# A change to a kernel

A Trainium2 kernel in raw Bass. Each change is traced through the code before it is run; then its result is given, and at the end why.

## The inputs

From the reference program:

~~~python
kernel_name = 'mk_audio_tower_d1_tok_audfeat512_r4_f529a3'
~~~

The reference program's inputs, by name, type and shape:

~~~text
x: float32 [8, 750, 23]
L0_tok_W: float32 [128, 115]
L0_tok_b: float32 [128]
L0_tok_gamma: float32 [128]
L0_tok_beta: float32 [128]
L0_attn_W_ih: float32 [256, 128]
L0_attn_W_hh: float32 [256, 256]
L0_attn_b_ih: float32 [256]
L0_attn_b_hh: float32 [256]
L0_attn_W_out: float32 [128, 256]
L0_attn_b_out: float32 [128]
L0_ffn_gate_w: float32 [4, 128]
L0_ffn_thr_w: float32 [1, 128]
L0_ffn_fc1_w: float32 [4, 128, 128]
L0_ffn_lora_A: float32 [4, 128, 16]
L0_ffn_lora_B: float32 [4, 16, 128]
L0_ffn_fc2_w: float32 [4, 128, 128]
~~~

## The kernel

This version passes the check below. Parts that the changes do not touch are left out, as marked.

~~~python
from contextlib import ExitStack
import concourse.bass as bass
from concourse import mybir
ALU = mybir.AluOpType
ACT = mybir.ActivationFunctionType
AX_X = mybir.AxisListType.X
F32 = mybir.dt.float32
F32R = mybir.dt.float32r
I32 = mybir.dt.int32
P = 128
EPS = 1e-5
def audio_tower(nc, x, tok_w, tok_b, tok_gamma, tok_beta, w_ih, w_hh, b_ih, b_hh, w_out, b_out,
                gate_w, thr_w, fc1_w, lora_a, lora_b, fc2_w, out):
    B, T, D = x.shape
    FEAT, PATCH = tok_w.shape
    CONTEXT = PATCH // D
    HID = w_hh.shape[0]
    KH = HID // P
    E, R = lora_a.shape[0], lora_a.shape[2]
    L = T - CONTEXT + 1
    CHUNKS = P // B
    G = 4
    STEPS = -(-L // (CHUNKS * G)) * G
    GROUPS = STEPS // G
    WARM = 20
    LAST = L - (CHUNKS - 1) * STEPS
    W = G * P
# ... lines 28 to 31 left out
    FIRST = GROUPS - WARM // G
    TOL = 2.0 ** -20
    assert KH == 2 and FEAT == P and E * ER == P and GROUPS % 2 == 0 and WARM % G == 0
    assert FULL % 2 == 0 and 0 < CUT < G and 2 * (WARM // G + 1) == GROUPS >= 6
    COLS = (CHUNKS - 1) * B
    with ExitStack() as ctx:
        def sb(name, shape, dt=F32):
            return ctx.enter_context(nc.sbuf_tensor(name, shape, dt))
# ... lines 40 to 45 left out
        wih_raw = sb("wih_raw", [P, KH, P])
        whh_raw = sb("whh_raw", [P, KH, HID])
# ... lines 48 to 50 left out
        gate_raw = sb("gate_raw", [ER, P])
        lorab_raw = sb("lorab_raw", [E * R, P])
        lora_a_sb = sb("lora_a_sb", [P, E, ER])
        tokw_t = sb("tokw_t", [PATCH, P])
        tok_bias = sb("tok_bias", [P, 1])
# ... lines 56 to 61 stand in the diff
        fc1_lo = sb("fc1_lo", [P, E * P], F32R)
        fc2_t = sb("fc2_t", [P, E * P])
        gate_t = sb("gate_t", [P, ER])
        lorab_t = sb("lorab_t", [P, E, ER])
        adapt = sb("adapt", [P, P])
        x_sb = sb("x_sb", [P, (STEPS + CONTEXT - 1) * D])
        x_piece = sb("x_piece", [P, 2, XW])
        patch_t = sb("patch_t", [PATCH, 2, W])
        y_sb = sb("y_sb", [P, GROUPS * W])
# ... lines 71 to 75 left out
        hb = sb("hb", [P, 2, W])
# ... lines 77 to 80 left out
        z_sb = sb("z_sb", [P, 2, W])
        h_tok = sb("h_tok", [P, GROUPS * W])
        a_in = sb("a_in", [P, GROUPS * W])
        state = sb("state", [P, KH, STEPS + 1, P])
        def h2_rows(g):
            return state[:, 0, bass.ds(G * g + 1, G), :]
        def z2_cols(g):
# ... lines 88 to 95 stand in the diff
        g_max = sb("g_max", [P, G])
        g_den = sb("g_den", [P, 2, G])
        g_inv = sb("g_inv", [P, 2, G])
        g_p = sb("g_p", [P, G, E])
        g_w = sb("g_w", [P, G, E])
# ... lines 101 to 105 left out
        w_feat = sb("w_feat", [P, W])
        hidden = sb("hidden", [P, 2, E, W])
        low = sb("low", [P, W])
        o_sb = sb("o_sb", [P, 2, W])
        diff = sb("diff", [P, KH, P])
        agree = sb("agree", [P, 1])
        cmp_col = sb("cmp_col", [P, 4])
        ok_f = sb("ok_f", [1, 1])
        ok_i = sb("ok_i", [1, 1], I32)
        bank = [ctx.enter_context(nc.psum_tensor(f"bank{i}", [P, W], F32)) for i in range(8)]
        names = """ident_zero ident_made x_landed x_landed2 tok_landed vec_landed rnn_landed fc1_landed ffn_landed
# ... lines 117 to 123 stand in the diff
            wf_ready fc1_done hidden_act hidden_dve low_done low_ready mix_done out_ready
            stored0 stored1 stored_cut"""
        S = {n: sem(n) for n in names.split()}
        def wait_past(eng, name, value):
            if not (isinstance(value, int) and value <= 0):
                eng.wait_ge(S[name], value)
        def wait_apart(eng, name, value):
            if not (isinstance(value, int) and value <= 0):
# ... lines 132 to 135 left out
        def group_of(u):
            return (u + FIRST) % GROUPS
        def one(j):
            return slice(j * P, (j + 1) * P)
        rb = [[bank[0], bank[1]], [bank[2], bank[3]]]
# ... lines 141 to 144 left out
        prep = [
            (0, [(tokw_raw[:, :], P, PATCH), (tokb_raw[:, :], 1, P)], [("tok_landed", 2)]),
            (0, [(wih_raw[:, m, :], P, P) for m in range(KH)] + [(vec_raw[:, :], 8, P)],
             [("rnn_landed", 2), ("vec_landed", 5)]),
            (3, [(fc1_raw[:, e, :], P, P) for e in range(E)], [("fc1_landed", 1)]),
            (1, [(whh_raw[:, m, k * P:(k + 1) * P], P, P) for m in range(KH) for k in range(KH)], []),
            (2, [(wout_raw[:, k * P:(k + 1) * P], P, P) for k in range(KH)]
             + [(gate_raw[:, :], ER, P), (lorab_raw[:, :], E * R, P)], [("ffn_landed", 6)]),
            (6, [(fc2_raw[:, e, :], P, P) for e in range(E)], []),
        ]
# ... lines 155 to 160 stand in the diff
            rows = STEPS + CONTEXT - 1
            early = (2 * G + CONTEXT - 1) * D
            def x_rows(a, b):
                sp.dma_start(x_sb[0:COLS, a:b], bass.AP(tensor=x.tensor, offset=a,
                             ap=[[STEPS * D, CHUNKS - 1], [T * D, B], [1, b - a]]))\
# ... lines 166 to 169 left out
            sp.dma_start(x_sb[COLS:P, 0:(LAST + CONTEXT - 1) * D],
                         bass.AP(tensor=x.tensor, offset=(CHUNKS - 1) * STEPS * D,
                                 ap=[[T * D, B], [1, (LAST + CONTEXT - 1) * D]])).then_inc(S["x_landed"], 16)
            x_rows(early, rows * D)
            sp.dma_start(wih_raw[:, :, :], w_ih.rearrange("(m h) i -> h m i", m=KH)).then_inc(S["rnn_landed"], 16)
            sp.dma_start(whh_raw[:, :, :], w_hh.rearrange("(m h) i -> h m i", m=KH)).then_inc(S["rnn_landed"], 16)
            sp.wait_ge(S["vec_zeroed"], 1)
            for r, v in ((4, b_ih), (6, b_hh)):
                sp.dma_start(vec_raw[r:r + 2, :], v.rearrange("(m h) -> m h", m=KH))\
# ... lines 179 to 189 left out
            def store(c0, n_chunks, g, half, steps, name):
                sp.dma_start(
                    bass.AP(tensor=out.tensor, offset=(c0 * STEPS + G * g) * P,
                            ap=[[STEPS * P, n_chunks], [L * P, B], [1, steps * P]]),
                    o_sb[c0 * B:(c0 + n_chunks) * B, half, 0:steps * P]).then_inc(S[name], 16)
            def store_all(n0):
                with sp.Fori(0, FULL // 2) as p:
# ... lines 197 to 205 left out
                with sp.Fori(FULL // 2 + 1, GROUPS // 2) as p:
# ... lines 207 to 218 left out
        def _(pool):
# ... lines 220 to 225 left out
            def piece(g, half):
                nc.gpsimd.tensor_copy(x_piece[:, half, :], x_sb[:, bass.ds(g * (G * D), XW)])\
# ... lines 228 to 231 left out
            with pool.Fori(1, GROUPS // 2) as p:
# ... lines 233 to 240 left out
            def inverse_std(half, ready, n, step, j0=0):
                wait_apart(pool, ready, n + 1)
                nc.gpsimd.tensor_scalar(ln_ve[:, half, j0:], ln_mv[:, half, j0:, 1], EPS, None, ALU.add)\
                    .then_inc(S[step], 1)
                pool.wait_ge(S[step], 2 * n + 1)
                nc.gpsimd.tensor_tensor(ln_rs[:, half, j0:], ln_ve[:, half, j0:], half_neg[:, j0:], ALU.pow)\
                    .then_inc(S[step], 1)
            pool.wait_ge(S["head_step"], HEAD_MOMENTS)
            nc.gpsimd.tensor_scalar(ln_ve[:, 0, 0:1], ln_mv[:, 0, 0:1, 1], EPS, None, ALU.add)\
                .then_inc(S["head_step"], 1)
            pool.wait_ge(S["head_step"], HEAD_VAR)
            nc.gpsimd.tensor_tensor(ln_rs[:, 0, 0:1], ln_ve[:, 0, 0:1], half_neg[:, 0:1], ALU.pow)\
# ... lines 253 to 267 stand in the diff
            for g in range(2, 5):
                z_copy(g, g % 2, g)
            inverse_std(0, "mv2_ready", GROUPS - 2, "ln2_step")
            z_copy(5, 1, 5)
            inverse_std(0, "mv2_ready", GROUPS - 1, "ln2_step")
            with pool.Fori(3, GROUPS // 2) as p:
# ... lines 274 to 277 left out
            with pool.If(ok == 0):
                with pool.Fori(0, GROUPS) as q:
                    inverse_std(0, "mv2_ready", GROUPS + q, "ln2_step")
                with pool.Fori(0, GROUPS // 2) as p:
# ... lines 282 to 285 left out
        def _(act):
            act.dma_start(tokb_raw[:, :], tok_b.rearrange("(a d) -> a d", a=1)).then_inc(S["tok_landed"], 16)
            def copied(dst, src):
                return nc.scalar.activation(dst, src, ACT.Copy)
# ... lines 290 to 292 left out
            with act.Fori(0, GROUPS // 2) as p:
                for half in range(2):
                    act.wait_ge(S["y_done"], 2 * p + half + 1)
                    nc.scalar.activation(y_sb[:, bass.ds((2 * p + half) * W, W)], bank[6 + half][:, :],
                                         ACT.Relu, bias=tok_bias[:, 0:1]).then_inc(S["y_ready"], 1)
            act.wait_ge(S["prep_done"], PREP_IH)
            copied(vecs[:, :], bank[0][:, KH * P:KH * P + 8])
            copied(wih_t[:, :], bank[0][:, 0:KH * P]).then_inc(S["prep_copied"], 1)
            act.wait_ge(S["prep_done"], PREP_FC1)
            copied(fc1_hi[:, :], bank[3][:, :]).then_inc(S["prep_copied"], 1)
            act.wait_ge(S["prep_done"], PREP_HH)
            copied(whh_t[:, :], bank[1][:, :]).then_inc(S["prep_copied"], 1)
            def bn_apply(u, half, j0=0, signal="hb_ready", j1=G):
                if not (isinstance(u, int) and u < 2):
                    act.wait_ge(S["h_done"], u - 1)
                nc.scalar.activation(hb[:, half, j0 * P:j1 * P],
                                     y_sb[:, bass.ds(group_of(u) * W + j0 * P, (j1 - j0) * P)], ACT.Identity,
                                     bias=bn_ab[:, 2:3], scale=bn_ab[:, 0:1]).then_inc(S[signal], 1)
            def keep_rows(u, half, j0=0):
                act.wait_ge(S["h_stats"], u + 1)
                copied(h_tok[:, bass.ds(group_of(u) * W + j0 * P, W - j0 * P)], h_bank[half][:, j0 * P:])\
                    .then_inc(S["h_kept"], 1)
            def keep_normed(u, half, j0=0):
                act.wait_ge(S["z_done"], u + 1)
                copied(a_in[:, bass.ds(group_of(u) * W + j0 * P, W - j0 * P)], z_bank[half][:, j0 * P:])\
                    .then_inc(S["a_ready"], 1)
            act.wait_ge(S["prep_done"], PREP_OUT)
            copied(wout_t[:, :], bank[2][:, 0:KH * P])
            copied(gate_t[:, :], bank[2][:, 2 * P:2 * P + ER])
            copied(lorab_t[:, :, 0:R], bank[2][:, 3 * P:3 * P + E * R].rearrange("p (e r) -> p e r", e=E))\
                .then_inc(S["prep_copied"], 1)
            act.wait_ge(S["prep_done"], PREP_FC2)
            copied(fc2_t[:, :], bank[6][:, :]).then_inc(S["prep_copied"], 1)
            act.wait_ge(S["bn_step"], 4)
            bn_apply(0, 0, signal="head_step", j1=1)
            bn_apply(0, 0, j0=1)
            act.wait_ge(S["prep_done"], len(prep) + 1)
            copied(adapt[:, :], h_bank[1][:, 0:P]).then_inc(S["adapt_done"], 1)
            bn_apply(1, 1)
            act.wait_ge(S["head_step"], HEAD_Z)
            head_cols = slice(FIRST * W, FIRST * W + P)
            copied(h_tok[:, head_cols], head_bank[:, 0:P]).then_inc(S["head_kept"], 1)
            keep_rows(0, 0, j0=1)
            act.wait_ge(S["head_step"], HEAD_BACK)
# ... lines 337 to 367 stand in the diff
                nc.scalar.activation(h_feat[:, :], wo_bank[:, :], ACT.Identity, bias=vecs[:, 2:3])\
                    .then_inc(S["hf_ready"], 1)
# ... lines 370 to 378 stand in the diff
                        if not first or g >= 3:
                            keep_z2(g - 3, g - 3)
                    if j == 2:
                        if first and g == 0:
                            keep_normed(GROUPS - 1, 1)
                        if not first or g >= 1:
# ... lines 385 to 395 stand in the diff
                copied(logit_f[:, :], gate_bank[:, 0:P]).then_inc(S["logit_ready"], 1)
            def unit(n, e, half):
                act.wait_ge(S["fc1_done"], E * n + e + 1)
                wait_past(act, "low_done", n - 1)
                nc.scalar.activation(hidden[:, half, e, :], fc_bank[e % 2][:, :], ACT.Relu)\
                    .then_inc(S["hidden_act"], 1)
            def spread_w(n):
                act.wait_ge(S["w_turned"], n + 1)
                wait_past(act, "low_ready", n)
                copied(w_feat[:, :], w_bank[:, :]).then_inc(S["wf_ready"], 1)
# ... lines 406 to 412 stand in the diff
            def widen_w(n):
                act.wait_ge(S["gate_step"], 10 * n + 10)
                wait_past(act, "w_turned", n)
                for j in range(G):
# ... lines 417 to 434 left out
            def experts(n0, hooks):
                logits(n0 + 1)
                for g in range(4):
                    group(g, n0 + g, g % 2, hook=hooks.get(g))
                with act.Fori(2, GROUPS // 2 - 1) as p:
                    for half in range(2):
# ... lines 441 to 451 stand in the diff
                        3: lambda: keep_z2(GROUPS - 1, GROUPS - 1)})
            act.wait_ge(S["ok_ready"], 1)
            ok = act.value_load(ok_i[0:1, 0:1], min_val=0, max_val=1)
            with act.If(ok == 0):
                with act.Fori(0, GROUPS) as q:
# ... lines 457 to 464 left out
        def _(dve):
# ... lines 466 to 471 left out
            for k in range(KH):
                nc.vector.memset(state[:, k, 0:2, :], 0.0).then_inc(S[f"state{k}"], 1)
# ... lines 474 to 478 left out
            def stats(g):
                wait_apart(dve, "y_ready", g + 1)
                nc.vector.bn_stats(bn_st[:, bass.ds(g, 1), :], y_sb[:, bass.ds(g * W, W)])\
                    .then_inc(S["bn_stats_done"], 1)
            def stats_short(g):
                wait_apart(dve, "y_ready", g + 1)
                nc.vector.bn_stats(bn_st[:, g, :], by_step(y_sb[:, g * W:(g + 1) * W])[:, :, 0:COLS])\
                    .then_inc(S["bn_stats_done"], 1)
            def stats_cut(g):
                dve.wait_ge(S["y_ready"], g + 1)
                nc.vector.bn_stats(bn_st[:, g, :], y_sb[:, g * W:g * W + CUT * P])
                nc.vector.bn_stats(bn_st[:, GROUPS, :], by_step(y_sb[:, g * W:(g + 1) * W])[:, CUT:G, 0:COLS])\
# ... lines 491 to 496 left out
            with dve.Fori(1, FULL // 2 + 1) as p:
# ... lines 498 to 507 left out
            nc.vector.tensor_tensor(bias_h[:, :], vecs[:, 4:6], vecs[:, 6:8], ALU.add)
            dve.wait_ge(S["prep_copied"], PREP_FC1)
            nc.vector.tensor_tensor(fc1_lo[:, :], bank[3][:, :], fc1_hi[:, :].bitcast(F32), ALU.subtract)\
# ... lines 511 to 516 left out
            nc.vector.tensor_tensor(bn_ab[:, 2:3], vecs[:, 1:2], bn_ab[:, 1:2], ALU.subtract)\
                .then_inc(S["bn_step"], 1)
            def ln1_stats(u, half, j0=0):
                wait_apart(dve, "h_done", u + 1)
                for j in range(j0, G):
                    last = nc.vector.bn_stats(ln_st[:, half, j, :], h_bank[half][:, one(j)])
                last.then_inc(S["h_stats"], 1)
            def ln1_moments(u, half, j0=0):
                wait_apart(dve, "h_stats", u + 1)
                for j in range(j0, G):
                    last = nc.vector.bn_aggr(ln_mv[:, half, j, :], ln_st[:, half, j, :])
                last.then_inc(S["ln_mv_ready"], 1)
            def ln1_norm(u, half, j0=0):
                dve.wait_ge(S["ln_step"], 2 * u + 2)
                dve.wait_ge(S["h_kept"], u + 1)
                wait_past(dve, "z_done", u - 1)
                for j in range(j0, G):
                    last = nc.vector.tensor_scalar(
# ... lines 535 to 543 stand in the diff
            dve.wait_ge(S["head_step"], HEAD_STATS)
            nc.vector.bn_aggr(ln_mv[:, 0, 0, :], ln_st[:, 0, 0, :]).then_inc(S["head_step"], 1)
            ln1_stats(0, 0, j0=1)
            ln1_moments(0, 0, j0=1)
            dve.wait_ge(S["head_step"], HEAD_RS)
            nc.vector.tensor_scalar(z_sb[:, 0, 0:P], head_bank[:, 0:P], ln_mv[:, 0, 0, 0:1], ln_rs[:, 0, 0:1],
                                    ALU.subtract, ALU.mult).then_inc(S["head_step"], 1)
# ... lines 551 to 573 stand in the diff
                                        ALU.add).then_inc(S["h2_ready"], 1)
            def h2_stats(q, n):
                wait_apart(dve, "h2_ready", n + 1)
                for j in range(G):
                    last = nc.vector.bn_stats(ln_st[:, 0, j, :], state[:, 0, bass.ds(G * q + j + 1, 1), :])
                last.then_inc(S["h2_stats"], 1)
            def h2_moments(n):
# ... lines 581 to 583 left out
                last.then_inc(S["mv2_ready"], 1)
            def h2_norm(q, n):
                dve.wait_ge(S["ln2_step"], 2 * n + 2)
                wait_past(dve, "z2_done", n)
                for j in range(G):
                    last = nc.vector.tensor_scalar(
# ... lines 590 to 599 stand in the diff
                        if j == 0:
                            h2_stats(g - 2, g - 2)
                        if j == 1:
                            h2_moments(g - 2)
                        if j == 2:
                            h2_norm(g - 2, g - 2)
                    if first and g == GROUPS - 1:
                        if j == 1:
                            split_z(0, 0, 0)
                        elif j == 2:
                            gates_a(0)
            def over_experts(v, n):
                return v.unsqueeze(2).to_broadcast([P, G, n])
            def gates_a(n):
# ... lines 614 to 618 left out
                nc.vector.tensor_tensor(g_in[:, :, 0:E], lg[:, :, 0:E], over_experts(g_max[:, :], E),
                                        ALU.subtract).then_inc(S["gate_step"], 1)
            def gates_b(n):
# ... lines 622 to 631 left out
                step(7, nc.vector.tensor_tensor(g_w[:, :, :], g_p[:, :, :],
                                                over_experts(g_inv[:, 1, :], E), ALU.subtract))
# ... lines 634 to 650 left out
            def add_up(g, n, half, earlier):
                dve.wait_ge(S["mix_done"], n + 1)
                wait_past(dve, f"stored{half}", 16 * earlier)
                nc.vector.tensor_tensor(by_step(o_sb[:, half, :]), by_step(mix_bank[:, :]), h2_rows(g), ALU.add)\
                    .then_inc(S["out_ready"], 1)
# ... lines 656 to 662 stand in the diff
                    gates_a(n + 1)
                if before:
                    weigh(n - 1)
                unit(n, 1, half)
                if a:
                    a()
                if more:
# ... lines 670 to 675 left out
            def experts(n0, hooks):
# ... lines 677 to 679 left out
                with dve.Fori(2, GROUPS // 2 - 1) as p:
                    for half in range(2):
                        group(2 * p + half, n0 + 2 * p + half, half, m0 + p)
                for half in range(2):
                    g = GROUPS - 2 + half
                    group(g, n0 + g, half, m0 + g // 2, more=(half == 0))
# ... lines 686 to 695 stand in the diff
                                    ALU.subtract).then_inc(S["diff_done"], 1)
            gates_b(0)
            dve.wait_ge(S["diff_turned"], 1)
            turned = cmp_bank[0:COLS, :].rearrange("p (a c) -> p a c", a=2)
            nc.vector.tensor_reduce(cmp_col[0:COLS, 0:2], turned, AX_X, ALU.max)
            nc.vector.tensor_reduce(cmp_col[0:COLS, 2:3], turned[:, 0, :], AX_X, ALU.min)\
                .then_inc(S["cmp_step"], 1)
            def agreement():
                dve.wait_ge(S["cmp_step"], 1)
                nc.vector.scalar_tensor_tensor(cmp_col[0:COLS, 3:4], cmp_col[0:COLS, 2:3], -1.0,
                                               cmp_col[0:COLS, 0:1], ALU.mult, ALU.max).then_inc(S["cmp_step"], 1)
                dve.wait_ge(S["cmp_step"], 2)
                nc.vector.scalar_tensor_tensor(agree[0:COLS, :], cmp_col[0:COLS, 1:2], TOL,
                                               cmp_col[0:COLS, 3:4], ALU.mult, ALU.is_ge).then_inc(S["cmp_step"], 1)
            def verdict():
                dve.wait_ge(S["cmp_turned"], 1)
                nc.vector.tensor_reduce(ok_f[:, :], cmp_bank[0:1, 0:COLS], AX_X, ALU.min)\
# ... lines 713 to 725 left out
            with dve.If(ok == 0):
                def redo_step(n, s, col):
                    dve.wait_ge(S["redo_pre"], n + 1)
                    for m in range(KH):
                        last = nc.vector.tensor_scalar(
                            state[:, m, bass.ds(s + 1, 1), bass.ds(col, B)], bank[m][:, 0:B],
                            bias_h[:, m:m + 1], 0.0, ALU.add, ALU.max)
                    last.then_inc(S["redo_state"], 1)
                dve.wait_ge(S["out_ready"], GROUPS)
                nc.vector.memset(state[:, :, 0, 0:B], 0.0).then_inc(S["redo_state"], 1)
                with dve.Fori(0, CHUNKS - 1) as c:
                    with dve.Fori(0, STEPS) as s:
                        redo_step(c * STEPS + s, s, c * B)
                    dve.wait_ge(S["redo_state"], (c + 1) * (STEPS + 1))
                    nc.vector.tensor_copy(state[:, :, 0, bass.ds(c * B + B, B)],
                                          state[:, :, STEPS, bass.ds(c * B, B)]).then_inc(S["redo_state"], 1)
                with dve.Fori(0, STEPS) as s:
                    redo_step((CHUNKS - 1) * STEPS + s, s, COLS)
                with dve.Fori(0, GROUPS) as q:
# ... lines 745 to 754 left out
        def _(pe):
            def turn(n):
# ... lines 757 to 759 left out
                for i, (src, rows, cols) in enumerate(sources):
                    last = nc.tensor.transpose(bank[b][0:cols, i * P:i * P + rows], src, ident[0:rows, 0:rows])
# ... lines 762 to 769 left out
            def patches(g, half):
                pe.wait_ge(S["piece_ready"], g + 1)
                wait_past(pe, "patch_copied", g - 1)
                for j in range(G):
                    last = nc.tensor.transpose(bank[4 + half][0:PATCH, one(j)],
# ... lines 775 to 789 left out
            with pe.Fori(2, GROUPS // 2) as p:
# ... lines 791 to 801 left out
            def ln1_turn(u, half, j0=0):
                pe.wait_ge(S["hb_ready"], u + 1)
                wait_past(pe, "h_kept", u - 1)
                for j in range(j0, G):
                    last = nc.tensor.transpose(h_bank[half][:, one(j)], hb[:, half, one(j)], ident[:, :])
                last.then_inc(S["h_done"], 1)
            def ln1_back(u, half, j0=0):
                pe.wait_ge(S["z_ready"], u + 1)
                wait_past(pe, "a_ready", u - 1)
                for j in range(j0, G):
                    last = nc.tensor.transpose(z_bank[half][:, one(j)], z_sb[:, half, one(j)], ident[:, :])
# ... lines 813 to 816 left out
            for e in range(E):
                last = nc.tensor.matmul(h_bank[1][ER * e:ER * (e + 1), 0:P], lorab_t[:, e, :],
                                        fc2_t[:, one(e)], start=True, stop=True)
# ... lines 820 to 822 left out
            nc.tensor.transpose(head_bank[:, 0:P], hb[:, 0, 0:P], ident[:, :]).then_inc(S["head_step"], 1)
            ln1_turn(0, 0, j0=1)
            pe.wait_ge(S["adapt_done"], 1)
            ln1_turn(1, 1)
# ... lines 827 to 876 stand in the diff
                mm = nc.tensor.matmul(wo_bank[:, :], wout_t[:, one(k)], state[:, k, bass.ds(G * q + 1, G), :],
                                      start=(k == 0), stop=(k == KH - 1))
                if k == KH - 1:
                    mm.then_inc(S["wout_done"], 1)
            def h2_turn(n):
                pe.wait_ge(S["hf_ready"], n + 1)
                wait_past(pe, "h2_ready", n)
                for j in range(G):
                    last = nc.tensor.transpose(h2_bank[:, one(j)], h_feat[:, one(j)], ident[:, :])
                last.then_inc(S["h2_done"], 1)
            def z2_turn(n):
                pe.wait_ge(S["z2_ready"], n + 1)
                wait_past(pe, "zf_ready", n)
# ... lines 890 to 901 stand in the diff
                        pe.wait_ge(S["a_ready"], GROUPS)
                    if j == 3 and (not first or g >= 2):
                        z2_turn(g - 2)
                    if not first or g >= 1:
                        if j < 2:
                            w_out(g - 1, j, g - 1)
                        elif j == 2:
                            h2_turn(g - 1)
                    if not more:
                        if j == 0:
                            gate(0, 0)
                        elif j == 1:
                            gate_turn(0)
                        elif j == 3:
                            gate(1, 1)
            def gate(n, half):
                pe.wait_ge(S["zc_ready"], n + 1)
                wait_past(pe, "gate_step", 10 * n - 7)
                for j in range(G):
                    last = nc.tensor.matmul(gate_bank[ER * j:ER * (j + 1), 0:P], gate_t[:, :],
                                            z_feat[:, half, one(j)], start=True, stop=True)
# ... lines 923 to 926 left out
            def fc1(n, e, half):
                if e == 3:
                    pe.wait_ge(S["hidden_dve"], n + 1)
                else:
                    wait_past(pe, "hidden_act", 3 * n + (-1, 0, 1)[e])
# ... lines 932 to 938 stand in the diff
            def low_rank(n, half):
                pe.wait_ge(S["hidden_act"], 3 * n + 3)
                pe.wait_ge(S["hidden_dve"], n + 1)
                wait_past(pe, "low_ready", n)
# ... lines 943 to 946 left out
            def w_turn(n):
                pe.wait_ge(S["w_ready"], n + 1)
                wait_past(pe, "wf_ready", n)
                for j in range(G):
                    last = nc.tensor.transpose(w_bank[:, one(j)], w_wide[:, j, :, :], ident[:, :])
                last.then_inc(S["w_turned"], 1)
            def mix(n):
                pe.wait_ge(S["low_ready"], n + 1)
                wait_past(pe, "out_ready", n)
                for j in range(G):
                    last = nc.tensor.matmul(mix_bank[:, one(j)], low[:, one(j)], adapt[:, :], start=True, stop=True)
# ... lines 958 to 976 left out
            def experts(n0, hooks):
                for g in range(4):
                    group(n0 + g, g % 2, before=(g > 0), **hooks.get(g, {}))
                with pe.Fori(2, GROUPS // 2 - 1) as p:
# ... lines 981 to 986 left out
            def compare():
                pe.wait_ge(S["diff_done"], 1)
                for k in range(KH):
                    nc.tensor.transpose(cmp_bank[0:COLS, one(k)], diff[:, k, 0:COLS], ident[:, :])
                    last = nc.tensor.transpose(cmp_bank[0:COLS, one(KH + k)], state[:, k, STEPS, 0:COLS],
                                               ident[:, :])
                last.then_inc(S["diff_turned"], 1)
            def finish_rnn():
                for k in range(KH):
                    w_out(GROUPS - 1, k, GROUPS - 1)
            def turn_agreement():
                pe.wait_ge(S["cmp_step"], 3)
                nc.tensor.transpose(cmp_bank[0:1, 0:COLS], agree[0:COLS, :], ident[0:COLS, 0:COLS])\
                    .then_inc(S["cmp_turned"], 1)
            def last_turn():
                pe.wait_ge(S["cmp_step"], 4)
# ... lines 1003 to 1012 stand in the diff
            experts(0, {0: {"a": finish_rnn, "b": turn_agreement},
                        1: {"b": last_turn},
                        2: {"b": lambda: z2_turn(GROUPS - 2)},
                        3: {"b": lambda: z2_turn(GROUPS - 1)}})
            pe.wait_ge(S["ok_ready"], 1)
            ok = pe.value_load(ok_i[0:1, 0:1], min_val=0, max_val=1)
            with pe.If(ok == 0):
                def redo_step(n, s, col):
                    pe.wait_ge(S["redo_state"], n)
                    for m in range(KH):
                        nc.tensor.matmul(bank[m][:, 0:B], wih_t[:, one(m)],
                                         a_in[:, bass.ds(s * P + col, B)], start=True, stop=False)
                        for k in range(KH):
                            last = nc.tensor.matmul(
                                bank[m][:, 0:B], whh_t[:, one(m * KH + k)],
                                state[:, k, bass.ds(s, 1), bass.ds(col, B)], start=False, stop=(k == KH - 1))
                    last.then_inc(S["redo_pre"], 1)
                with pe.Fori(0, CHUNKS - 1) as c:
                    with pe.Fori(0, STEPS) as s:
                        redo_step(c * (STEPS + 1) + s + 1, s, c * B)
                with pe.Fori(0, STEPS) as s:
                    redo_step((CHUNKS - 1) * (STEPS + 1) + s + 1, s, COLS)
                pe.wait_ge(S["redo_state"], CHUNKS * (STEPS + 1))
                pe.wait_ge(S["out_ready"], GROUPS)
                with pe.Fori(0, GROUPS) as q:
                    for k in range(KH):
# ... lines 1039 to 1049 left out
def kernel(**inputs):
# ... lines 1051 to 1060 left out
    B, T, D = inputs['x'].shape
    O, F = inputs['L0_tok_W'].shape
    out = nc.dram_tensor("out_dram", (B, T - F // D + 1, O), _mybir.dt.float32, kind="ExternalOutput").ap()
# ... lines 1064 to 1066 left out
~~~

## The check

Each version is built for the chip and then run in the instruction-level simulator with its race detector on. The run must end, and the outputs must be finite and agree with the reference within bounds. A version can fail by a data race, a semaphore race, a deadlock, NaN or inf, wrong values, a read of memory that it has not written, or a refusal by the build. The simulator fills memory that was never written with NaN and refuses most reads of bytes that still belong to an earlier tile. The race detector takes semaphore waits and drains, with what follows from them, as order. Queue order serves between TensorE's matmuls and transposes, except in the row-tile case below; on another engine it does not order a compute instruction's write after an earlier compute instruction's read, whatever the distance. It also counts as data races, when nothing orders them, two engines on one PSUM bank and 32-partition quadrant, reads included; two matmuls from different row tiles of one tiling mode into one bank and quadrant; and two Pool instructions in which different Q7 cores both read or both write the same 16 partitions, the cores being counted from each operand's start partition. A wait on an engine's compute instruction covers its earlier compute instructions. Most reads of SBUF or PSUM bytes last written under another tensor's name are refused, padding included.

## Change 1, to the kernel above

~~~diff
--- before.py
+++ after.py
@@ -56,6 +56,8 @@
         vecs = sb("vecs", [P, 8])
         bias_h = sb("bias_h", [P, KH])
         wih_t = sb("wih_t", [P, KH * P])
+        wih_hi = sb("wih_hi", [P, KH * P], F32R)
+        wih_lo = sb("wih_lo", [P, KH * P], F32R)
         whh_t = sb("whh_t", [P, KH * KH * P])
         wout_t = sb("wout_t", [P, KH * P])
         fc1_hi = sb("fc1_hi", [P, E * P], F32R)
@@ -88,8 +90,8 @@
             return y_sb[:, bass.ds(g * W, W)]
         h_feat = sb("h_feat", [P, W])
         z_feat = sb("z_feat", [P, 2, W])
-        z_hi = sb("z_hi", [P, 2, W], F32R)
-        z_lo = sb("z_lo", [P, 2, W], F32R)
+        part_hi = sb("part_hi", [P, 2, W], F32R)
+        part_lo = sb("part_lo", [P, 2, W], F32R)
         logit_f = sb("logit_f", [P, P])
         g_in = sb("g_in", [P, G, E + 1])
         g_exp = sb("g_exp", [P, G, E + 1])
@@ -117,7 +119,7 @@
             zeroed x_zeroed vec_zeroed prep_done prep_copied adapt_done
             piece_ready patch_done patch_copied y_done y_ready bn_stats_done bn_step bn_pool
             head_step head_kept hb_ready h_done h_stats h_kept ln_mv_ready ln_step z_ready z_done a_ready
-            pre0 pre1 state0 state1
+            wih_hi_ready wih_split in_hi_ready in_lo_ready in_used pre0 pre1 state0 state1
             diff_done diff_turned cmp_step cmp_turned ok_ready redo_pre redo_state
             wout_done hf_ready h2_done h2_ready h2_stats mv2_ready ln2_step z2_ready z2_done zf_ready
             fc1_split zc_ready zhi_ready zlo_ready gate_done logit_ready logit_turned gate_step gate_sum exp_ready w_ready w_turned
@@ -155,6 +157,12 @@
         PREP_TOK, PREP_IH, PREP_FC1, PREP_HH, PREP_OUT, PREP_FC2 = range(1, len(prep) + 1)
         HEAD_HB, HEAD_TURNED, HEAD_STATS, HEAD_MOMENTS, HEAD_VAR, HEAD_RS, HEAD_Z, HEAD_BACK, HEAD_A = range(1, 10)
         head_bank = bank[7]
+        WHOLE = 3
+        WARMUPS = WARM // G
+        SPLITS = WARMUPS - WHOLE + GROUPS
+        HEAD_PARITY = (WARMUPS + 1) % 2
+        def split_of(g):
+            return g + WARMUPS - WHOLE
         block = ctx.enter_context(nc.Block())
         @block.sync
         def _(sp):
@@ -253,15 +261,33 @@
                 .then_inc(S["head_step"], 1)
             inverse_std(0, "ln_mv_ready", 0, "ln_step", j0=1)
             inverse_std(1, "ln_mv_ready", 1, "ln_step")
-            with pool.Fori(1, GROUPS // 2) as p:
+            pool.wait_ge(S["wih_hi_ready"], 1)
+            nc.gpsimd.tensor_tensor(wih_lo[:, :], wih_t[:, :], wih_hi[:, :].bitcast(F32), ALU.subtract)\
+                .then_inc(S["wih_split"], 1)
+            def split_in(g, at, half):
+                n = split_of(g)
+                pool.wait_ge(S["in_hi_ready"], n + 1)
+                wait_past(pool, "in_used", n - 1)
+                nc.gpsimd.tensor_tensor(part_lo[:, half, :], a_in[:, bass.ds(at * W, W)],
+                                        part_hi[:, half, :].bitcast(F32), ALU.subtract)\
+                    .then_inc(S["in_lo_ready"], 1)
+            for i in range(WARMUPS):
                 for half in range(2):
-                    inverse_std(half, "ln_mv_ready", 2 * p + half, "ln_step")
+                    inverse_std(half, "ln_mv_ready", 2 * i + 2 + half, "ln_step")
+                if i >= 1:
+                    g = i + 2 - WARMUPS
+                    split_in(g, g % GROUPS, g % 2)
             def z_copy(g, half, n):
                 pool.wait_ge(S["zf_ready"], n + 1)
                 wait_apart(pool, "gate_done", n - 1)
                 nc.gpsimd.tensor_copy(z_feat[:, half, :], z2_cols(g)).then_inc(S["zc_ready"], 1)
-            with pool.Fori(0, GROUPS - 3) as q:
-                inverse_std(0, "mv2_ready", q, "ln2_step")
+            split_in(2, 2, 0)
+            split_in(3, 3, 1)
+            with pool.Fori(1, GROUPS // 2 - 1) as p:
+                for half in range(2):
+                    inverse_std(0, "mv2_ready", 2 * p + half - 2, "ln2_step")
+                    split_in(2 * p + half + 2, 2 * p + half + 2, half)
+            inverse_std(0, "mv2_ready", GROUPS - 4, "ln2_step")
             z_copy(0, 0, 0)
             z_copy(1, 1, 1)
             inverse_std(0, "mv2_ready", GROUPS - 3, "ln2_step")
@@ -337,31 +363,37 @@
             copied(a_in[:, head_cols], z_bank[0][:, 0:P]).then_inc(S["head_step"], 1)
             keep_rows(1, 1)
             bn_apply(2, 0)
-            def relu1(n, slot, a, parity, cols):
+            def relu1(n, slot, a, parity, j, cols):
                 act.wait_ge(S["pre1"], n + 1)
-                nc.scalar.activation(state[:, 1, slot, a:a + cols], rb[1][parity][:, 0:cols], ACT.Relu,
-                                     bias=bias_h[:, 1:2]).then_inc(S["state1"], 1)
-            def warm(i, more):
+                nc.scalar.activation(state[:, 1, slot, a:a + cols], rb[1][parity][:, j * P:j * P + cols],
+                                     ACT.Relu, bias=bias_h[:, 1:2]).then_inc(S["state1"], 1)
+            def split_in(g, at, half):
+                if isinstance(g, int):
+                    act.wait_ge(S["a_ready"], min(g + WARMUPS + 1, GROUPS))
+                wait_past(act, "in_used", split_of(g) - 1)
+                copied(part_hi[:, half, :], a_in[:, bass.ds(at * W, W)]).then_inc(S["in_hi_ready"], 1)
+            copied(wih_hi[:, :], wih_t[:, :]).then_inc(S["wih_hi_ready"], 1)
+            for i in range(WARMUPS):
                 a, b = 2 * i + 2, 2 * i + 3
-                if isinstance(i, int) and i == 0:
-                    relu1(0, 1, B, 0, COLS)
+                parity = (i - WARMUPS) % 2
+                if i == 0:
+                    relu1(0, 1, B, HEAD_PARITY, 0, COLS)
                     keep_normed(0, 0, j0=1)
                 else:
                     keep_normed(a - 2, 0)
-                    relu1(G * i, 1, B, 0, COLS)
+                    relu1(G * i, 1, B, parity, 0, COLS)
                 bn_apply(b, 1)
-                relu1(G * i + 1, 0, B, 1, COLS)
+                relu1(G * i + 1, 0, B, parity, 1, COLS)
                 keep_rows(a, 0)
-                if more:
+                if i < WARMUPS - 1:
                     bn_apply(a + 2, 0)
-                relu1(G * i + 2, 1, B, 0, COLS)
+                relu1(G * i + 2, 1, B, parity, 2, COLS)
                 keep_normed(b - 2, 1)
                 keep_rows(b, 1)
-                relu1(G * i + 3, 0, B, 1, COLS)
-            warm(0, True)
-            with act.Fori(1, WARM // G - 1) as i:
-                warm(i, True)
-            warm(WARM // G - 1, False)
+                relu1(G * i + 3, 0, B, parity, 3, COLS)
+                if i >= 1:
+                    g = i + 2 - WARMUPS
+                    split_in(g, g % GROUPS, g % 2)
             def attn_out(n):
                 act.wait_ge(S["wout_done"], n + 1)
                 wait_past(act, "h2_done", n)
@@ -370,9 +402,11 @@
             def keep_z2(q, n):
                 act.wait_ge(S["z2_done"], n + 1)
                 copied(z2_cols(q), z2_bank[:, :]).then_inc(S["zf_ready"], 1)
-            def main(g):
+            def main(g, parity):
                 first = isinstance(g, int)
                 for j in range(G):
+                    if j == 1 and (not first or g + 2 < GROUPS):
+                        split_in(g + 2, g + 2, parity)
                     if j == 0:
                         if first and g == 0:
                             keep_normed(GROUPS - 2, 0)
@@ -385,11 +419,12 @@
                             attn_out(g - 1)
                     if first and g == GROUPS - 1:
                         if j == 1:
+                            act.wait_ge(S["in_used"], SPLITS)
                             split_z(0, 0, 0)
                             logits(0)
                         elif j == 3:
                             exponentials(0)
-                    relu1(WARM + G * g + j, bass.ds(G * g + j + 1, 1), 0, j % 2, P)
+                    relu1(WARM + G * g + j, bass.ds(G * g + j + 1, 1), 0, parity, j, P)
             def logits(n):
                 act.wait_ge(S["gate_done"], n + 1)
                 wait_past(act, "logit_turned", n)
@@ -406,7 +441,7 @@
             def split_z(g, n, half):
                 act.wait_ge(S["zf_ready"], n + 1)
                 wait_past(act, "fc1_done", E * (n - 1))
-                copied(z_hi[:, half, :], z2_cols(g)).then_inc(S["zhi_ready"], 1)
+                copied(part_hi[:, half, :], z2_cols(g)).then_inc(S["zhi_ready"], 1)
             def exponentials(n):
                 act.wait_ge(S["gate_step"], 10 * n + 3)
                 nc.scalar.activation(g_exp[:, :, :], g_in[:, :, :], ACT.Exp).then_inc(S["exp_ready"], 1)
@@ -441,11 +476,13 @@
                         group(2 * p + half, n0 + 2 * p + half, half)
                 group(GROUPS - 2, n0 + GROUPS - 2, 0, left=1)
                 group(GROUPS - 1, n0 + GROUPS - 1, 1, left=0)
-            for g in range(3):
-                main(g)
-            with act.Fori(3, GROUPS - 1) as g:
-                main(g)
-            main(GROUPS - 1)
+            for g in range(4):
+                main(g, g % 2)
+            with act.Fori(2, GROUPS // 2 - 1) as p:
+                for parity in range(2):
+                    main(2 * p + parity, parity)
+            for g in (GROUPS - 2, GROUPS - 1):
+                main(g, g % 2)
             keep_z2(GROUPS - 3, GROUPS - 3)
             experts(0, {0: lambda: attn_out(GROUPS - 1),
                         2: lambda: keep_z2(GROUPS - 2, GROUPS - 2),
@@ -535,9 +572,9 @@
                         z_sb[:, half, one(j)], h_tok[:, bass.ds(group_of(u) * W + j * P, P)],
                         ln_mv[:, half, j, 0:1], ln_rs[:, half, j:j + 1], ALU.subtract, ALU.mult)
                 last.then_inc(S["z_ready"], 1)
-            def relu0(n, slot, a, parity, cols):
+            def relu0(n, slot, a, parity, j, cols):
                 dve.wait_ge(S["pre0"], n + 1)
-                nc.vector.tensor_scalar(state[:, 0, slot, a:a + cols], rb[0][parity][:, 0:cols],
+                nc.vector.tensor_scalar(state[:, 0, slot, a:a + cols], rb[0][parity][:, j * P:j * P + cols],
                                         bias_h[:, 0:1], 0.0, ALU.add, ALU.max).then_inc(S["state0"], 1)
             dve.wait_ge(S["head_step"], HEAD_TURNED)
             nc.vector.bn_stats(ln_st[:, 0, 0, :], head_bank[:, 0:P]).then_inc(S["head_step"], 1)
@@ -551,23 +588,21 @@
             ln1_stats(1, 1)
             ln1_norm(0, 0, j0=1)
             ln1_moments(1, 1)
-            def warm(i):
+            for i in range(WARMUPS):
                 a, b = 2 * i + 2, 2 * i + 3
-                relu0(G * i, 1, B, 0, COLS)
-                if isinstance(i, int) and i == 0:
+                parity = (i - WARMUPS) % 2
+                relu0(G * i, 1, B, HEAD_PARITY if i == 0 else parity, 0, COLS)
+                if i == 0:
                     ln1_norm(1, 1)
                 ln1_stats(a, 0)
-                relu0(G * i + 1, 0, B, 1, COLS)
+                relu0(G * i + 1, 0, B, parity, 1, COLS)
                 ln1_moments(a, 0)
                 ln1_stats(b, 1)
-                relu0(G * i + 2, 1, B, 0, COLS)
+                relu0(G * i + 2, 1, B, parity, 2, COLS)
                 ln1_moments(b, 1)
                 ln1_norm(a, 0)
-                relu0(G * i + 3, 0, B, 1, COLS)
+                relu0(G * i + 3, 0, B, parity, 3, COLS)
                 ln1_norm(b, 1)
-            warm(0)
-            with dve.Fori(1, WARM // G) as i:
-                warm(i)
             def h2(q, n):
                 dve.wait_ge(S["h2_done"], n + 1)
                 nc.vector.tensor_tensor(h2_rows(q), by_step(h2_bank[:, :]), by_step(h_tok[:, bass.ds(q * W, W)]),
@@ -590,10 +625,10 @@
                         z_sb[:, 0, one(j)], state[:, 0, bass.ds(G * q + j + 1, 1), :],
                         ln_mv[:, 0, j, 0:1], ln_rs[:, 0, j:j + 1], ALU.subtract, ALU.mult)
                 last.then_inc(S["z2_ready"], 1)
-            def main(g):
+            def main(g, parity):
                 first = isinstance(g, int)
                 for j in range(G):
-                    relu0(WARM + G * g + j, bass.ds(G * g + j + 1, 1), 0, j % 2, P)
+                    relu0(WARM + G * g + j, bass.ds(G * g + j + 1, 1), 0, parity, j, P)
                     if j == 3 and (not first or g >= 1):
                         h2(g - 1, g - 1)
                     if not first or g >= 2:
@@ -656,7 +691,7 @@
             def split_z(g, n, half):
                 dve.wait_ge(S["zhi_ready"], n + 1)
                 wait_past(dve, "fc1_done", E * (n - 1))
-                nc.vector.tensor_tensor(z_lo[:, half, :], z2_cols(g), z_hi[:, half, :].bitcast(F32), ALU.subtract)\
+                nc.vector.tensor_tensor(part_lo[:, half, :], z2_cols(g), part_hi[:, half, :].bitcast(F32), ALU.subtract)\
                     .then_inc(S["zlo_ready"], 1)
             def group(g, n, half, pair, more=True, before=True, a=None, b=None):
                 if more:
@@ -686,10 +721,12 @@
                 weigh(n0 + GROUPS - 1)
                 add_up(GROUPS - 1, n0 + GROUPS - 1, 1, m0 + GROUPS // 2 - 1)
             for g in range(2):
-                main(g)
-            with dve.Fori(2, GROUPS - 1) as g:
-                main(g)
-            main(GROUPS - 1)
+                main(g, g)
+            with dve.Fori(1, GROUPS // 2 - 1) as p:
+                for parity in range(2):
+                    main(2 * p + parity, parity)
+            for g in (GROUPS - 2, GROUPS - 1):
+                main(g, g % 2)
             dve.wait_ge(S["state0"], WARM + STEPS + 1)
             dve.wait_ge(S["state1"], WARM + STEPS + 1)
             nc.vector.tensor_tensor(diff[:, :, 0:COLS], state[:, :, 0, B:P], state[:, :, STEPS, 0:COLS],
@@ -827,50 +864,64 @@
             keep_clock(z_bank[0], 7)
             pe.wait_ge(S["head_step"], HEAD_Z)
             nc.tensor.transpose(z_bank[0][:, 0:P], z_sb[:, 0, 0:P], ident[:, :]).then_inc(S["head_step"], 1)
-            def project(parity, col, cols):
+            def project(parity, j0, j1, at):
                 for m in range(KH):
-                    nc.tensor.matmul(rb[m][parity][:, 0:cols], wih_t[:, one(m)],
-                                     a_in[:, bass.ds(col, cols)], start=True, stop=False)
-            def recur(n, parity, rhs, cols):
-                for k in range(KH):
-                    pe.wait_ge(S["state0" if k == 0 else "state1"], n + 1)
-                    for m in range(KH):
-                        mm = nc.tensor.matmul(rb[m][parity][:, 0:cols], whh_t[:, one(m * KH + k)],
-                                              rhs(k), start=False, stop=(k == KH - 1))
-                        if k == KH - 1:
-                            mm.then_inc(S["pre0" if m == 0 else "pre1"], 1)
-            WARM_COL = (STEPS - WARM) * P
+                    nc.tensor.matmul(rb[m][parity][:, j0 * P:j1 * P], wih_t[:, one(m)],
+                                     a_in[:, at * W + j0 * P:at * W + j1 * P], start=True, stop=True)
+            def project_whole(parity, m, at):
+                nc.tensor.matmul(rb[m][parity][:, :], wih_t[:, one(m)], a_in[:, bass.ds(at * W, W)],
+                                 start=True, stop=True)
+            def project_parts(g, parity, m):
+                n = split_of(g)
+                if m == 0:
+                    pe.wait_ge(S["in_hi_ready"], n + 1)
+                    pe.wait_ge(S["in_lo_ready"], n + 1)
+                for i, (w, a) in enumerate(((wih_hi, part_hi), (wih_hi, part_lo), (wih_lo, part_hi))):
+                    mm = nc.tensor.matmul(rb[m][parity][:, :], w[:, one(m)], a[:, parity, :],
+                                          start=(i == 0), stop=(i == 2))
+                if m == KH - 1:
+                    mm.then_inc(S["in_used"], 1)
+            def recur(n, parity, j, rhs, cols, last):
+                for m in range(KH):
+                    for k in range(KH):
+                        if m == 0:
+                            pe.wait_ge(S["state0" if k == 0 else "state1"], n + 1)
+                        mm = nc.tensor.matmul(rb[m][parity][:, j * P:j * P + cols], whh_t[:, one(m * KH + k)],
+                                              rhs(k), start=False, stop=(k == KH - 1),
+                                              skip_group_check=True)
+                    mm.then_inc(S["pre0" if m == 0 else "pre1"], 1)
             pe.wait_ge(S["fc1_split"], 1)
             pe.wait_ge(S["head_step"], HEAD_A)
-            project(0, WARM_COL, COLS)
-            def warm(i, more):
+            project(HEAD_PARITY, 0, 1, FIRST)
+            for i in range(WARMUPS):
                 a, b = 2 * i + 2, 2 * i + 3
-                for j in range(G):
-                    recur(G * i + j, j % 2, lambda k: state[:, k, j % 2, B:P], COLS)
-                    if isinstance(i, int) and i == 0 and j == 0:
+                parity = (i - WARMUPS) % 2
+                for j in range(G):
+                    recur(G * i + j, HEAD_PARITY if i == j == 0 else parity, j,
+                          lambda k: state[:, k, j % 2, B:P], COLS, j == G - 1 or i == j == 0)
+                    if i == 0 and j == 0:
                         ln1_back(0, 0, j0=1)
                         ln1_turn(2, 0)
                         pe.wait_ge(S["a_ready"], 1)
                         pe.wait_ge(S["head_kept"], 1)
-                    if j < G - 1:
-                        project((j + 1) % 2, WARM_COL + (G * i + j + 1) * P, COLS)
-                    elif more:
-                        pe.wait_ge(S["a_ready"], i + 2)
-                        project(0, WARM_COL + (G * i + G) * P, COLS)
-                    else:
-                        project(0, 0, P)
+                        project(parity, 1, G, FIRST)
+                    elif i + 1 < WHOLE:
+                        if j == 3 or (i > 0 and j == 2):
+                            pe.wait_ge(S["a_ready"], i + 2)
+                            for m in (range(KH) if i == 0 else (j - 2,)):
+                                project_whole(1 - parity, m, FIRST + i + 1)
+                    elif j >= 2:
+                        if i + 1 == WHOLE and j == 2:
+                            pe.wait_ge(S["wih_split"], 1)
+                        project_parts(i + 1 - WARMUPS, 1 - parity, j - 2)
                     if j == 0:
                         ln1_back(b - 2, 1)
                     elif j == 1:
                         ln1_turn(b, 1)
-                    elif j == 2 and more:
+                    elif j == 2 and i < WARMUPS - 1:
                         ln1_turn(a + 2, 0)
                     elif j == 3:
                         ln1_back(a, 0)
-            warm(0, True)
-            with pe.Fori(1, WARM // G - 1) as i:
-                warm(i, True)
-            warm(WARM // G - 1, False)
             def w_out(q, k, n):
                 if k == 0:
                     wait_past(pe, "hf_ready", n)
@@ -890,12 +941,14 @@
                 for j in range(G):
                     last = nc.tensor.transpose(z2_bank[:, one(j)], z_sb[:, 0, one(j)], ident[:, :])
                 last.then_inc(S["z2_done"], 1)
-            def main(g, more):
+            def main(g, parity):
                 first = isinstance(g, int)
-                for j in range(G):
-                    recur(WARM + G * g + j, j % 2, lambda k: state[:, k, bass.ds(G * g + j, 1), :], P)
-                    if j < G - 1 or more:
-                        project((j + 1) % 2, (G * g + j + 1) * P, P)
+                more = not first or g < GROUPS - 1
+                for j in range(G):
+                    recur(WARM + G * g + j, parity, j, lambda k: state[:, k, bass.ds(G * g + j, 1), :], P,
+                          j == G - 1)
+                    if j >= 2 and more:
+                        project_parts(g + 1, 1 - parity, j - 2)
                     if first and g == 0 and j == 1:
                         ln1_back(GROUPS - 1, 1)
                     if j == 3 and first and g == 0:
@@ -932,7 +985,7 @@
                 if e == 0:
                     pe.wait_ge(S["zhi_ready"], n + 1)
                     pe.wait_ge(S["zlo_ready"], n + 1)
-                for i, (w, z) in enumerate(((fc1_hi, z_hi), (fc1_hi, z_lo), (fc1_lo, z_hi))):
+                for i, (w, z) in enumerate(((fc1_hi, part_hi), (fc1_hi, part_lo), (fc1_lo, part_hi))):
                     mm = nc.tensor.matmul(fc_bank[e % 2][:, :], w[:, one(e)], z[:, half, :],
                                           start=(i == 0), stop=(i == 2))
                 mm.then_inc(S["fc1_done"], 1)
@@ -1003,10 +1056,12 @@
                 h2_turn(GROUPS - 1)
             pe.wait_ge(S["h_kept"], GROUPS)
             for g in range(2):
-                main(g, True)
-            with pe.Fori(2, GROUPS - 1) as g:
-                main(g, True)
-            main(GROUPS - 1, False)
+                main(g, g)
+            with pe.Fori(1, GROUPS // 2 - 1) as p:
+                for parity in range(2):
+                    main(2 * p + parity, parity)
+            for g in (GROUPS - 2, GROUPS - 1):
+                main(g, g % 2)
             pe.wait_ge(S["state0"], WARM + STEPS + 1)
             pe.wait_ge(S["state1"], WARM + STEPS + 1)
             compare()
~~~

### Trace

1. Hunks in the diff's order.
 - SBUF: `wih_hi` and `wih_lo` (F32R) are new; `z_hi`/`z_lo` become `part_hi`/`part_lo`.
 - Semaphores `wih_hi_ready`, `wih_split`, `in_hi_ready`, `in_lo_ready`, `in_used` are new. Constants `WHOLE`, `WARMUPS`, `SPLITS`, `HEAD_PARITY`, `split_of` are new.
 - Pool: computes `wih_lo`, adds `split_in`, and interleaves it with its `inverse_std` calls.
 - ACT: `relu1` reads column block j of `rb[1][parity]`. It adds `wih_hi` and `split_in`, unrolls the warm loop and pairs the main loop. It waits on `in_used` before `split_z`.
 - DVE: `relu0` likewise; warm unrolled, main paired; `split_z` renamed.
 - PE: projections fill a whole bank per group, `recur` accumulates per block with m outside k, and there are new waits; `fc1` renamed.

2. Constants. `2 * (WARM // G + 1) == GROUPS` with WARM=20 and G=4 gives GROUPS=12, STEPS=48, FIRST=7, WARMUPS=5, SPLITS=14 and HEAD_PARITY=0. `split_of(g)` is g+2. Warm parities for i=0..4 are 1,0,1,0,1, and main group g uses g%2, so banks alternate across the boundary.

3. Which projections land where? Head: `project(0, 0, 1, 7)` fills block 0 of banks 0 and 2. At i=0, j=0, `project(1, 1, 4, 7)` fills blocks 1..3 of banks 1 and 3. At i=0, j=3, group 8 goes to parity 0. At i=1, j=2 and 3, group 9 goes to parity 1, one m each. At i=2, `project_parts(-2)` goes to parity 0; i=3 takes -1 to parity 1; i=4 takes 0 to parity 0. Main g takes g+1 to 1-g%2, up to g=10 taking 11. Every block is filled before its `recur`.

4. Is accumulation sound with `start=False` throughout `recur`? The projection's `start=True` clears the bank's bits and sets them on its columns; the Trainium skill (PSUM) says a later matmul without the flag adds where the bit is set. No second `start=True` enters that bank until its next group. The head sits in bank 0/2 while blocks 1..3 sit in bank 1/3, so the second head projection clears nothing live. The sums hold.

5. Can PE write a bank that ACT or DVE still reads? `recur` n waits `state0` ≥ n+1 before its first write to `rb[0][parity]`, and one memset increment plus n relus make n+1, so relu0 n-1 has left the bank. Both waits precede any m=1 write, so relu1 n-1 has left `rb[1][parity]`. `pre0` fires after m=0 finishes, and of the `rb` banks PE then writes only `rb[1]` or the other parity. A projection at j=2 or 3 enters the other parity, whose last reader was the previous group's j=3, waited for at this group's j=0. At i=0, j=3, banks 0 and 2 had only relu 0 as reader. The old k-outer order, which wrote `rb[1]` after the `state0` wait alone, is gone; the whole-bank sharing here needs both state waits before that write. No conflict.

6. Is a state slot overwritten while m=1 still reads it? In warm, recur n reads slot n%2 and relu n writes the other. Readers of that other slot belong to recur n-1, complete before `pre0` of n. Main's relus write distinct slots, and `h2`, which rewrites them, waits `h2_done`, raised on PE after those reads. Closed.

7. `part_hi` reuse. ACT `split_in` for split n waits `in_used` ≥ n-1, meaning split n-2 (same half) is consumed. `in_used` is raised on PE's last m=1 matmul, after PE saw `in_lo_ready`, so Pool's read is covered as well. Pool has the same wait before `part_lo`. Splits are -2..1 in warm, 2..5 in static mains 0..3, 6..11 in p=2..4: 14. Pool does -2..1, then 2, 3, then p=1..4 for 4..11: also 14.

8. Who orders ACT's own read of `a_in`? Group g is u=g+5, and the static wait is `min(g + WARMUPS + 1, GROUPS)`: -2 gives 4, 5 gives 11. At the end of warm i=1, `keep_normed(3)` has been issued, so 4 is reachable; at i=4, g=1 needs 7 of 10 issued. In the loop there is no such wait: group 6 is u=11, copied at main(0), j=2. The first loop trip g=4 waits `in_used` ≥ 7, raised by PE in main(3), after PE's `pe.wait_ge(S["a_ready"], GROUPS)` in main(0). That chain covers group 6. Groups 7..11 are older. Pool reads after `in_hi_ready`, itself after these.

9. Weights. `wih_hi` is copied on ACT from `wih_t`, which ACT wrote long before; ACT has since waited `bn_step` 4, raised by DVE after it waited `prep_copied` for PREP_FC1. `wih_lo` waits `wih_hi_ready`, and PE waits `wih_split` at i=2, j=2, before its first use of either. Pool's operands are all SBUF at partition 0, legal for that engine.

10. Could the engines wait on each other for ever? Pool i=1: `inverse_std` 4 and 5 need DVE's warm i=1, then split -2 needs ACT's end of i=1; PE first needs it at i=2, j=2. Pool i=2 then needs `ln_mv_ready` for 6 and 7, available from recur j=1 and j=2 of i=2, issued before any wait on split -1 at i=3. Middle main trip: Pool's `inverse_std(k)` needs DVE main(k+2), j=1; then split k+4 needs ACT main(k+2), j=1; PE needs it in main(k+3), j=2. DVE's `h2_norm(k)` at main(k+2), j=2 needs that inverse_std, preceded by split k+3 from ACT main(k+1), and, for k ≥ 1, PE's `z2_turn(k-1)` in main(k+1), j=3. ACT's `in_used` wait in main(g) is g+3, met by PE main(g-1), j=3. After the Pool loop (0..7) comes `GROUPS - 4` = 8, then 9 as before. No cycle.

11. Phase change to experts. ACT main(11), j=1 waits `in_used` ≥ 14, raised by PE main(10), j=3 on group 11. Then `split_z` writes `part_hi`; DVE writes `part_lo` after `zhi_ready`, inheriting that order. Each new semaphore is raised only by compute instructions of one engine, so no count can be met by a wrong increment.

12. Loop coverage: DVE and PE do 0,1, 2..9, 10, 11; ACT does 0..3, 4..9, 10, 11. The conditions on `first` hold for static 10 and 11, including `more` false only at 11. `state0` ends at 20+48+1, as waited.

13. Values: three F32R products replace one fp32 product, the method already used for `fc1`. Warm groups -2 and -1 use the same split as their main counterparts, so over these two groups the agreement check compares like with like, and the fallback recomputes otherwise. Space grows by 2 KiB per partition; the total cannot be formed because several allocations are left out.

14. Forecast: the riskiest new access is the whole-bank sharing between `recur` and the relus, closed by both state waits standing before any write of the next block. The loop's unwaited `a_in` read is closed through `in_used`. Unseen space and `skip_group_check` remain. A pass is expected.

Verdict before the run: it passes the check (chance of passing: 83 in 100).

### Result

The version passed the check.

## Why change 1 passed

A near version failed with a data race:

~~~text
RaceCondition: Single-core race (core 0)
READ(a_in) without proper synchronization with prior op WRITE(a_in) which is Activation instruction #50, but this READ is only synchronized with Activation instructions through #49.
Prior Instruction I-657 : ACT Activation wait:S[z_done]>=4 out=[dt.float32@a_in_set+5120:[[6144, 128], [1, 512]]] in=[dt.float32@bank7_set:[[512, 128], [1, 512]], 0, 1, 0] func=ActivationFunctionType.Copy  update:S[a_ready]++1
Current Instruction I-662 : ACT Activation out=[dt.float32r@part_hi_set:[[1024, 128], [1, 512]]] in=[dt.float32@a_in_set+5120:[[6144, 128], [1, 512]], 0, 1, 0] func=ActivationFunctionType.Copy  update:S[in_hi_ready]++1
~~~

From that version to this one:

~~~diff
--- before.py
+++ after.py
@@ -369,4 +369,6 @@
                                      ACT.Relu, bias=bias_h[:, 1:2]).then_inc(S["state1"], 1)
             def split_in(g, at, half):
+                if isinstance(g, int):
+                    act.wait_ge(S["a_ready"], min(g + WARMUPS + 1, GROUPS))
                 wait_past(act, "in_used", split_of(g) - 1)
                 copied(part_hi[:, half, :], a_in[:, bass.ds(at * W, W)]).then_inc(S["in_hi_ready"], 1)
~~~

The place most easily broken is ACT reading its own earlier output. `keep_normed` writes `a_in`, and `split_in` on the same engine reads it into `part_hi`. The message's rule is that the read must be synchronised with that write; coming later on ACT did not count.

In the near version, the first split (g=-2, split number 0) had no wait. `wait_past(act, "in_used", split_of(g) - 1)` gets -1 and emits nothing, and I-662 indeed carries no wait. It reads `a_in` at element 5120, which is group 10 (10·512). The blamed write I-657 is `keep_normed(3)`, waiting `z_done>=4` and raising `a_ready`.

The added `act.wait_ge(S["a_ready"], min(g + WARMUPS + 1, GROUPS))` asks for 4 there, exactly the count after `keep_normed(3)`. For g=-2 to 5 it asks for 4 to 11, one past u=g+5.

The loop's splits 6 to 11 have no such wait. Group 6 is u=11, written in main(0). The first loop trip waits `in_used` ≥ 7, raised on PE after PE's wait for `a_ready` = GROUPS; groups 7 to 11 are older. The whole-bank sharing holds because `recur` waits for `state0` before its first write to `rb[0]`, and for both states before its first write to `rb[1]`.

The trace in hindsight. One clause is false: step 14 puts both state waits before any write of the next block, but `recur` issues its first matmul, for m=0 and k=0, after the `state0` wait alone. Step 5 states the order correctly, and it is enough, since in these loops only `relu0` reads `rb[0]`. Step 8 decided the place that the near version got wrong: it asked who orders ACT's own read of `a_in`, gave 4 for g=-2 and 11 for g=5, and found the `in_used` ≥ 7 chain for group 6. These recount correctly, as do the 14 splits of step 7 and the waits of step 10. Step 14 named the PSUM sharing as riskiest, but it also named the `a_in` read. Step 9's order of `wih_t` before `wih_hi` rests partly on left-out `bn_step` lines. The pass settles, for the build and simulator, the space, `skip_group_check` and the value bounds left open in steps 13 and 14. It settles nothing about the chip.

To carry over. When a change makes an engine read a buffer that the same engine wrote earlier, find the semaphore wait or drain that covers its newest write of the bytes read, including the first trips where `wait_past` drops its wait because the value is not positive.
